# A change to a kernel

A Trainium2 kernel in Tile. Each change is traced through the code before it is run; then its result is given, and at the end why.

## The inputs

From the reference program:

~~~python
kernel_name = 'mk_conv_attn_hybrid_d4_conv_nchw256_acf0f1'
~~~

The reference program's inputs, by name, type and shape:

~~~text
x: float32 [2, 256, 56, 56]
L0_conv_qkv_w: float32 [768, 256]
L0_conv_qkv_b: float32 [768]
L0_conv_proj_w: float32 [256, 256]
L0_conv_proj_b: float32 [256]
L0_conv_relative_bias: float32 [169, 8]
L1_conv_W: float32 [256, 4]
L1_conv_b: float32 [256]
L2_attn_norm_w: float32 [6, 256]
L2_attn_in_proj_w: float32 [6, 256, 1024]
L2_attn_conv_w: float32 [6, 512, 4]
L2_attn_conv_b: float32 [6, 512]
L2_attn_x_proj_w: float32 [6, 512, 48]
L2_attn_dt_proj_w: float32 [6, 16, 512]
L2_attn_dt_proj_b: float32 [6, 512]
L2_attn_A_log: float32 [6, 512, 16]
L2_attn_D: float32 [6, 512]
L2_attn_out_proj_w: float32 [6, 512, 256]
L2_attn_norm_f_w: float32 [256]
L2_ffn_attention_mask: float32 [8, 1, 1, 4096]
L2_ffn_wr: float32 [256, 1]
L2_ffn_br: float32 [1]
L2_ffn_w1: float32 [256, 1024]
L2_ffn_b1: float32 [1024]
L2_ffn_w2: float32 [1024, 256]
L2_ffn_b2: float32 [256]
L3_attn_fc_w: float32 [256, 256]
L3_attn_fc_b: float32 [256]
L3_attn_score_w: float32 [256]
L3_ffn_router_w: float32 [8, 256]
L3_ffn_w1: float32 [8, 256, 256]
L3_ffn_b1: float32 [8, 256]
L3_ffn_w2: float32 [8, 256, 256]
L3_ffn_b2: float32 [8, 256]
~~~

## The kernel

This version passes the check below. Parts that the changes do not touch are left out, as marked.

~~~python
import heapq
from collections import deque
from contextlib import ExitStack
import numpy as np
import concourse.bass as bass
import concourse.tile as tile
from concourse import mybir
from concourse.masks import make_identity
from concourse._compat import with_exitstack
F32 = mybir.dt.float32
I32 = mybir.dt.int32
U32 = mybir.dt.uint32
AF = mybir.ActivationFunctionType
ALU = mybir.AluOpType
AX = mybir.AxisListType
PSUM = bass.MemoryType.PSUM
DRAM = bass.MemoryType.DRAM
P = 128
B = 2
C = 256
HW = 56
S = HW * HW
# ... lines 23 to 25 left out
WS = 7
LW = HW - WS + 1
KK = WS * WS
QI = HW - 6
QS = HW + 16
QE = QS - QI
HD = 32
DI = 512
NB = DI // P
# ... lines 35 to 37 left out
MT = 448
MCH = S // MT
MTG = 112
BIG, TINY, CAP = 1e30, 1e-27, 40.0
TK = 112
NTK = S // TK
KEEP = S // 2 - 1
FH = 1024
NE = 8
GT = 4 * TK
NG = S // GT
NF = (KEEP + TK) // TK
NQ = (2 * S + NE * (P - 1)) // P
V_L = 94
V_B1, V_FCB, V_SCORE, V_BR, V_T = 0, 8, 10, 12, 13
def chunk(c, n=NT):
    return slice(c * n, (c + 1) * n)
# ... lines 55 to 62 left out
    def take(tile, h, main):
        s = h - 3 if 3 <= h < HW - 3 else QI + (h if h < 3 else h - (HW - 6))
        if not main or (tile, s) in used:
            s = HW
            while (tile, s) in used:
                s += 1
        assert s < QS
        used.add((tile, s))
        return s
# ... lines 72 to 98 left out
def conv_phase(tc: tile.TileContext, table, I, t1_d, r_d):
    nc = tc.nc
    CT = 448
    NC = S // CT
    CR = CT // HW
    KT = 2 * HW
    GT = 7
    NG = HW // GT
    GS = GT * QS
    scale = HD**-0.5
    ends, ctx = ExitStack(), ExitStack()
    ep = ends.enter_context(tc.tile_pool(name="cv_end", bufs=1, side="right"))
    pmm = ends.enter_context(tc.tile_pool(name="cv_pmm", bufs=2, space=PSUM, side="right"))
    pout = ends.enter_context(tc.tile_pool(name="cv_pout", bufs=2, space=PSUM, side="right"))
    dp = ends.enter_context(tc.tile_pool(name="cv_dram", bufs=1, space=DRAM))
    cp = ctx.enter_context(tc.tile_pool(name="cv_const", bufs=1))
    twop = ctx.enter_context(tc.tile_pool(name="cv_two", bufs=2))
    wp = ctx.enter_context(tc.tile_pool(name="cv_work", bufs=2))
# ... lines 117 to 125 left out
    free = xg[0].rearrange("p k s -> p (k s)")
    free = [free[:, chunk(n, 2 * CT)].rearrange("p (k s) -> p k s", k=2) for n in range(7)]
    free += [ep.tile([P, 2, CT], F32, name=f"xo{n}") for n in range(3)]
    def load(b):
        for j in range(0, S, 2 * CT):
            z = min(j + 2 * CT, S)
            for k in range(2):
                nc.sync.dma_start(xg[b][:, k, HW + j : HW + z], x_v[b, :, k, j:z])
# ... lines 134 to 140 left out
    vec = ep.tile([P, 8], F32, name="vec")
# ... lines 142 to 157 left out
    def position():
        for i in range(S // (2 * TK)):
            pp = mm()
# ... lines 161 to 172 left out
    def normalise(b):
        x = xg[b]
        st = [wp.tile([P, NC, 6], F32, name=f"st{k}") for k in range(2)]
# ... lines 176 to 179 left out
        mv, gm, rs = [], [], []
        for k in range(2):
            mv.append(wp.tile([P, 2], F32, name=f"mv{k}"))
# ... lines 183 to 187 left out
        for k in range(2):
            gm.append(wp.tile([P, 1], F32, name=f"gm{k}"))
# ... lines 190 to 198 left out
        for k in range(2):
            rs.append(wp.tile([P, 1], F32, name=f"rs{k}"))
# ... lines 201 to 211 left out
    def project(b, i, j, f):
        ps = mm()[:, :CT]
# ... lines 214 to 220 left out
        nc.scalar.activation(
            to, ps, AF.Identity, bias=vec[:, 2 * i + f : 2 * i + f + 1],
            scale=scale if i == 0 else 1.0,
# ... lines 224 to 229 left out
    runs, seconds = [[] for _ in range(HW)], []
    seen = {}
    for tile_, s, h, w, _ in sorted(key_plan(), key=lambda e: (e[2], e[3], e[1] >= HW)):
# ... lines 233 to 238 left out
        if a:
            w0, n, at0, step = a[-1]
# ... lines 241 to 245 left out
    turn = [0]
    def move(pairs):
        for to, of in pairs:
            (nc.vector.tensor_copy, nc.gpsimd.tensor_copy)[turn[0] % 2](to, of)
            turn[0] += 1
    def places(h):
        for w, n, at, step in runs[h]:
# ... lines 253 to 289 left out
        ps = pout.tile([P, 512], F32, name="po")[:, :CT]
# ... lines 291 to 295 left out
    def wide(t):
# ... lines 297 to 299 left out
        ps = mean(xo)
# ... lines 301 to 305 left out
        ps = mean(sq)
# ... lines 307 to 338 left out
    tables, values, outs, scored = {}, {}, {}, {}
# ... lines 340 to 357 left out
        ps = mm()[:KT].rearrange("p (n c) -> p n c", n=2)
# ... lines 359 to 371 left out
        ps = psc.tile([P, 2, 512], F32, name="ps")
# ... lines 373 to 387 left out
        scored[n, f, p] = ps
    def weigh(n, f, p):
        _, mk, bm = tables[n]
# ... lines 391 to 396 left out
        scored[n, f, p] = at
    def apply(n, f, p):
        g = n % NG
        at = scored.pop((n, f, p))
        if p == 0:
            outs[n, f] = pout.tile([P, 512], F32, name="po")
        po = outs[n, f]
        for r in range(GT):
            for i in range(2):
                hd = p + 2 * i
                nc.tensor.matmul(
                    po[chunk(hd, HD), chunk(r, QS)],
                    lhsT=values[n][:, r, f * P + hd * HD : f * P + (hd + 1) * HD],
                    rhs=at[:, i, chunk(r, QS)], start=True, stop=True,
                    tile_position=(0, HD * hd),
                )
        if p == 1:
            nc.scalar.copy(
                sk[:, f, g * GT : (g + 1) * GT, :],
                outs.pop((n, f))[:, :GS].rearrange("p (t s) -> p t s", s=QS),
            )
# ... lines 418 to 431 left out
        for _ in side:
# ... lines 433 to 438 left out
    for _ in range(9):
        next(embedding)
    for n, _ in enumerate(normalise(0)):
        if n >= 2 * NC:
            next(embedding, None)
    for _ in embedding:
# ... lines 445 to 456 left out
    for i in range(4):
        value_part(NG, i)
    next(first)
    for j in range(NC):
        keys(1, j)
        for _ in range(5):
            next(first)
        for f in range(2):
            project(1, 0, j, f)
        spread(j)
    for _ in first:
        pass
# ... lines 469 to 480 stand in the diff
    wtp = pool("mb_weights")
    one = pool("mb_one")
    pmm = pool("mb_pmm", space=PSUM)
    pac = pool("mb_pac", space=PSUM)
    dp = ctx.enter_context(tc.tile_pool(name="mb_dram", bufs=2, space=DRAM))
    starting = ExitStack()
    pearly = starting.enter_context(
        tc.tile_pool(name="mb_early", bufs=2, space=PSUM, reuse_waits="tile")
    )
    ident = cp.tile([P, P], F32, name="mb_ident")
    make_identity(nc, ident)
    mean_w = ones_column(nc, cp, 1.0 / C, "mb_mean_w")
    eps = ones_column(nc, cp, 1e-5, "mb_eps")
    one_col = ones_column(nc, cp, 1.0, "one_col")
    cap = ones_column(nc, cp, CAP, "cap")
    sum_w = cp.tile([P, HD], F32, name="sum_w")
    nc.sync.dma_start(sum_w, I["sum_w"])
    normf = cp.tile([P, 2], F32, name="normf")
    nc.sync.dma_start(normf, I["normf_vec"])
    t1_v = t1_d.rearrange("b (k p) s -> b p k s", p=P)
    t2_v = t2_d.rearrange("b (k p) s -> b p k s", p=P)
    res = cp.tile([P, 2, S], F32, name="res")
    bcs = [cp.tile([P, 8, T + 4], F32, name="bc0")[:, :, 2:]]
    nc.gpsimd.memset(bcs[0][:, :, T:], 0.0)
    dtrs, dturs = [], []
    def wide(t):
        return t.unsqueeze(1).to_broadcast([P, 2, t.shape[-1]])
    early = [True]
    def mm(what=None, d=0):
        if early[0]:
            return pearly.tile([P, 512], F32, name="early")
        ps = pmm.tile([P, 512], F32, name="mm", tag="mm")
# ... lines 513 to 519 left out
    def load_layer(layer):
        vec = wtp.tile([P, V_L], F32, name="vec", bufs=2)
# ... lines 522 to 530 left out
        L = dict(
# ... lines 532 to 551 left out
    M = {"dt": cp.tile([P, NB, T + 4], F32, name="dt")[:, :, 3 : T + 3]}
    us = [cp.tile([P, T + 3], F32, name=f"u{n}") for n in range(2)]
    hzs = [cp.tile([P, 2 * NB, T], F32, name="hz0")]
# ... lines 555 to 565 left out
        ps = M["mm"] = mm(what, d)[:, :T]
# ... lines 567 to 580 left out
        ps = M["mm"] = mm("u_convolve", d)[:, :T]
# ... lines 582 to 605 left out
        ps = M["mm"] = mm("x_project")[: DTR + 2 * DS, :T]
# ... lines 607 to 623 left out
        ps = M["mm"] = mm("dt_project", d)[:, :T]
        nc.tensor.matmul(ps, lhsT=w_dt[:, chunk(d, P)], rhs=xd, start=True, stop=True)
    def dt_keep(j, d):
        L = layer_of(j + 1)
# ... lines 628 to 636 left out
        ps = M["mm"] = mm()[:, :T]
        nc.tensor.matmul(ps, lhsT=ident, rhs=M["dt"][:, d, :], start=True, stop=False)
        nc.tensor.matmul(ps, lhsT=ident, rhs=over[d], start=False, stop=True)
# ... lines 640 to 654 left out
        ps = M["mm"] = mm("n_squares" if key == "n" else None)
# ... lines 656 to 661 left out
    def root(key):
        rs = M[key] = one.tile([MTG, ng], F32, name="rs" + key)
        table.exp()
        nc.scalar.activation(rs, M["mm"][:MTG, :ng], AF.Ln, bias=eps[:MTG])
        nc.scalar.activation(rs, rs, AF.Exp, scale=-0.5)
    def spread(key):
        rs, ps = M[key], mm("n_spread" if key == "n" else None)
# ... lines 669 to 687 left out
        ps = M["mm"] = mm("y_project", k)[:, :T]
# ... lines 689 to 693 left out
        nc.tensor.matmul(ps, lhsT=ident, rhs=residual(j - 1)[:, k, :], start=False, stop=True)
    def y_keep(j, k):
        nc.scalar.copy(residual(j - 1)[:, k, :], M["mm"])
    A = {}
    def f_load(j):
        A["t1"] = M["t1"]
        nc.sync.dma_start(A["t1"], t1_v[A["b"], :, :, chunk(A["c"], T)])
    def l_squares(j):
        squares(res[:, :, chunk(A["c"], T)], "s")
    def l_weighted(j):
        A["o"] = one.tile([P, 2, T], F32, name="o", tag="sq")
        weighted(A["o"], res[:, :, chunk(A["c"], T)], M["mm"], normf)
    def l_out(j):
        nc.gpsimd.tensor_tensor(A["t1"], A["t1"], A["o"], ALU.add)
# ... lines 708 to 710 left out
    def s_root(j):
        root("s")
    def s_spread(j):
# ... lines 714 to 729 left out
    layers, QS, X, D, acc = {}, {}, {}, {}, {}
# ... lines 731 to 735 left out
    def decays(i):
        j, s, k, ng, pr = at(i)
        L, dtr = layers[chunks[j][:2]], QS[j][k][0]
        da = M["da"].tile([P, 1024], F32, name="da")
        table.exp()
        D[i] = da[:, 512 - R : 512 + R]
        for g in range(2):
            col = (4 * k + 2 * pr + g) * 4 + ng
            nc.scalar.activation(
                D[i][:, chunk(g, R)], dtr[:, 2 * pr + g, :], AF.Exp,
                scale=L["am"][:, col : col + 1],
# ... lines 747 to 750 left out
    def inputs(i):
        j, s, k, ng, pr = at(i)
        Q = QS[j]
        X[i] = M["x"].tile([P, 2 * R], F32, name="x")
# ... lines 755 to 773 left out
    def gather(i):
        j, s, k, ng, pr = at(i)
        L, Q = layers[chunks[j][:2]], QS[j]
# ... lines 777 to 802 left out
    def load(j):
        QS[j + 2] = {}
        b, layer, c = chunks[j + 2]
        if (b, layer) not in layers:
            loading[j] = load_layer(layer)
            layers[b, layer] = next(loading[j])
# ... lines 809 to 826 left out
        for _ in loading.pop(j, ()):
            pass
    places = {
# ... lines 830 to 884 left out
    n, nj = len(chunks) * ns, len(chunks)
    events = []
    def put(place, what, *args):
        events.append((place, len(events), what, args))
    def spare(j, b, c):
        def begin(_):
            A.update(b=b, c=c)
        put(j * ns + min(last.values()) - 0.001, begin, j)
        for what, place in last.items():
            put(j * ns + place, what, j)
# ... lines 895 to 901 left out
            put(i + -0.3413, fetch, i)
    for j in range(-2, nj + 1):
        for (what, *args), place in places.items():
            target = {"y": j - 1, "n": j + 2, "l": j + 2}.get(what.__name__[0], j + 1)
            if 0 <= target < nj:
                put(j * ns + place, what, j, *args)
    for j in range(-2, nj):
        for n in range(9):
            put(j * ns + places[load_rest,] - 0.45 * (n + 1), load_more, j)
    for j in range(nj):
# ... lines 912 to 919 stand in the diff
    def go_on():
        for _ in conv:
            pass
# ... lines 923 to 930 stand in the diff
        )
# ... lines 932 to 938 stand in the diff
            nc.gpsimd.memset(dturs[n][:, :, T:], 0.0)
        nc.gpsimd.memset(bcs[1][:, :, T:], 0.0)
    begin()
    parts = 46
    for n in range(parts):
        put(-62.0 + n * 54.0 / parts, next, conv, None)
# ... lines 945 to 950 stand in the diff
        self.heap, self.busy, self.free, self.parked, self.flags = [], {}, {}, {}, set()
    def push(self, at, process, value=None):
        heapq.heappush(self.heap, (at, self.count, process, value))
        self.count += 1
    def own(self, name, tiles):
        self.free[name] = deque(tiles)
    def give(self, name, tile):
        if self.parked.get(name):
            self.push(self.now, self.parked[name].popleft(), tile)
        else:
            self.free[name].append(tile)
    def done(self, *flag):
        self.flags.add(flag)
        for process in self.parked.pop(flag, ()):
            self.push(self.now, process)
    def start(self, *processes):
        for process in processes:
            self.push(self.now, process)
    def run(self):
        while self.heap:
            self.now, _, process, value = heapq.heappop(self.heap)
            while True:
                try:
                    what, arg = process.send(value)
                except StopIteration:
                    break
                value = None
                if what == "take":
                    if not self.free[arg]:
                        self.parked.setdefault(arg, deque()).append(process)
                        break
                    value = self.free[arg].popleft()
                elif what == "need":
                    if arg not in self.flags:
                        self.parked.setdefault(arg, deque()).append(process)
                        break
                else:
                    at = self.now + arg
                    if what != "wait":
                        at = self.busy[what] = max(self.now, self.busy.get(what, 0.0)) + arg
                    self.push(at + 0.1, process)
# ... lines 992 to 1003 stand in the diff
        return cp.tile(shape, dtype, name=name)
    def load(shape, name, src):
        t = fixed(shape, name)
        nc.sync.dma_start(t, src)
# ... lines 1008 to 1066 stand in the diff
    def col(i):
        return vec[:, i : i + 1]
    def four(g):
        return slice(4 * g, 4 * g + 4)
    def move(which, dst, src):
        if which == "ACT":
            nc.scalar.copy(dst, src)
        else:
            nc.vector.tensor_copy(dst, src)
        return which, 0.65
    def turn(dst, src, n, engines=("ACT", "DVE")):
        for k in range(2):
            ps = yield take("turn")
            for i in range(n):
                nc.tensor.transpose(ps[:, chunk(i, TK)], src(i)[:, chunk(k, P)], ident[:TK, :TK])
            yield "PE", 0.2 * n
            yield move(engines[k], dst[:, k, : n * TK], ps[:, : n * TK])
# ... lines 1084 to 1097 stand in the diff
        )
    def apply(b, g, dst):
        for n, i in enumerate(range(4 * g, 4 * g + 4)):
            nc.vector.tensor_scalar(
                dst[:, n, :], t[b][:, i, :], mv[b][:, i, 0:1], rs[b][:, i : i + 1],
                ALU.subtract, ALU.mult,
            )
        yield "DVE", 1.6
    def add_own(b, g):
        for i in range(4 * g, 4 * g + 4):
            nc.scalar.activation(
# ... lines 1109 to 1115 stand in the diff
        )
    def rows_of(d, b, g):
        return d[b][chunk(g, GT), :].rearrange("(n p) c -> p n c", p=TK)
    def fetch(dst, src, index, bound):
        nc.gpsimd.indirect_dma_start(
# ... lines 1121 to 1134 stand in the diff
                for k in range(2):
                    nc.tensor.transpose(
                        ps[:TK, i * C + k * P : i * C + k * P + P],
                        x[:, k, chunk(2 * n + i, TK)], ident,
                    )
            yield "PE", 0.8
            yield move(
                "ACT", t[b][:, 4 * g + 2 * n : 4 * g + 2 * n + 2, :],
# ... lines 1143 to 1169 stand in the diff
    whole = fixed([TK, NTK], "sm_whole", I32)
    base, digit, left, count = [fixed([TK, 1], f"sm_{n}") for n in ("base", "dg", "left", "cnt")]
    keep = fixed([TK, 1], "sm_keep")
    nc.vector.memset(keep, float(KEEP))
    cand = fixed([TK, 15], "cand")
    reached = fixed([TK, 15], "reached")
    def total(n, src, ps):
        nc.tensor.matmul(ps[:TK, :n], lhsT=ones, rhs=src, start=True, stop=True)
        return "PE", 0.4
    def radix(key, left):
        nc.vector.memset(base, 0.0)
        junk = yield take("pair")
        cmp = junk[:TK].rearrange("p n c -> p (n c)")[:, : 15 * NTK].rearrange(
            "p (d i) -> p d i", d=15
        )
        ps = yield take("mid")
        for d in (4096.0, 256.0, 16.0, 1.0):
            nc.vector.tensor_scalar(cand, places[:, 1:16], d, base, ALU.mult, ALU.add)
            nc.vector.tensor_tensor(
                cmp, key.unsqueeze(1).to_broadcast([TK, 15, NTK]),
                cand.unsqueeze(2).to_broadcast([TK, 15, NTK]), ALU.is_ge,
            )
            nc.vector.tensor_reduce(reached, cmp, AX.X, ALU.add)
            yield "DVE", 1.3
            yield total(15, reached, ps)
            nc.vector.tensor_scalar(
                cand, ps[:TK, :15], left, 0.0, ALU.is_ge, ALU.add, accum_out=digit
            )
            nc.vector.scalar_tensor_tensor(base, digit, d, base, ALU.mult, ALU.add)
            yield "DVE", 0.4
        flow.give("mid", ps)
        flow.give("pair", junk)
    def prefix(dst, mask, n):
        ps = yield take("mid")
# ... lines 1204 to 1219 left out
    def invert(ps, row, column, nr, nc_, first, last):
        for q in range(4):
            a = yield take("chan")
            h = yield take("chan")
# ... lines 1224 to 1226 left out
            own = h[:TK].rearrange("p k s -> p (k s)")[:, : 7 * nc_].rearrange(
# ... lines 1228 to 1230 left out
            nc.vector.tensor_tensor(
                one, places[:, :nr].unsqueeze(1).to_broadcast([TK, 7, nr]),
                row[:, s].unsqueeze(2).to_broadcast([TK, 7, nr]), ALU.is_equal,
            )
            nc.vector.tensor_tensor(
                own, places[:, :nc_].unsqueeze(1).to_broadcast([TK, 7, nc_]),
                column[:, s].unsqueeze(2).to_broadcast([TK, 7, nc_]), ALU.is_equal,
            )
            nc.vector.tensor_tensor(
                own, own, token[:, s].unsqueeze(2).to_broadcast([TK, 7, nc_]), ALU.mult
            )
            yield "DVE", 2.0
            for i in range(7):
                nc.tensor.matmul(
                    ps[:nr, :nc_], lhsT=one[:, i, :], rhs=own[:, i, :],
                    start=(first and q == 0 and i == 0), stop=(last and q == 3 and i == 6),
                )
            yield "PE", 2.6
            flow.give("chan", a)
# ... lines 1250 to 1256 stand in the diff
        bits = score[b].bitcast(I32)
        nc.vector.tensor_single_scalar(whole, bits, 16, ALU.logical_shift_right)
        nc.vector.tensor_copy(hi, whole)
        nc.vector.tensor_single_scalar(whole, bits, 65535, ALU.bitwise_and)
        nc.vector.tensor_copy(lo, whole)
        nc.vector.tensor_scalar(neg, hi, 32768.0, 0.0, ALU.is_ge, ALU.add)
        for key, flip in ((hi, 32767.0), (lo, 65535.0)):
            nc.vector.scalar_tensor_tensor(gt, neg, -2.0, key, ALU.mult, ALU.mult)
            nc.vector.tensor_tensor(key, key, gt, ALU.add)
            nc.vector.scalar_tensor_tensor(key, neg, flip, key, ALU.mult, ALU.add)
        nc.vector.tensor_scalar(hi, hi, 32768.0, 0.0, ALU.add, ALU.add)
        yield "DVE", 1.5
        yield from radix(hi, keep)
        nc.vector.tensor_scalar(gt, hi, base, 0.0, ALU.is_gt, ALU.add, accum_out=count)
        nc.vector.tensor_scalar(eq, hi, base, 0.0, ALU.is_equal, ALU.add)
        nc.vector.scalar_tensor_tensor(lo, lo, 1.0, eq, ALU.add, ALU.mult)
        nc.vector.tensor_scalar(lo, lo, -1.0, 0.0, ALU.add, ALU.add)
        yield "DVE", 0.6
        ps = yield take("mid")
        yield total(1, count, ps)
        nc.vector.tensor_tensor(left, keep, ps[:TK, :1], ALU.subtract)
        flow.give("mid", ps)
        yield from radix(lo, left)
        nc.vector.tensor_scalar(eq, lo, base, 0.0, ALU.is_gt, ALU.add, accum_out=count)
        nc.vector.tensor_tensor(gt, gt, eq, ALU.add)
        nc.vector.tensor_scalar(eq, lo, base, 0.0, ALU.is_equal, ALU.add)
        yield "DVE", 0.5
        ps = yield take("mid")
        yield total(1, count, ps)
        nc.vector.tensor_tensor(left, left, ps[:TK, :1], ALU.subtract)
        flow.give("mid", ps)
        ps, each = yield from prefix(place, eq, 1)
        yield exclusive(place, ps, each, 1)
        nc.vector.scalar_tensor_tensor(eq, place, left, eq, ALU.is_lt, ALU.mult)
        nc.vector.tensor_tensor(gt, gt, eq, ALU.add)
        ps, each = yield from prefix(place, gt, 1)
        yield exclusive(place, ps, each, 1)
        nc.vector.scalar_tensor_tensor(
            place, place, -float(KEEP + 1), gt, ALU.add, ALU.mult
        )
        nc.vector.tensor_scalar(place, place, float(KEEP + 1), 0.0, ALU.add, ALU.add)
        nc.vector.tensor_copy(slots[b][:, 2, :], place)
        nc.vector.memset(high, 0.0)
        for q in range(1, NF + 1):
            nc.vector.scalar_tensor_tensor(
                high, place, float(q * TK), high, ALU.is_ge, ALU.add
            )
        nc.vector.scalar_tensor_tensor(lo, high, -float(TK), place, ALU.mult, ALU.add)
        yield "DVE", 2.0
        ps = yield take("mid")
        yield from invert(ps, lo, high, TK, NF, True, True)
        nc.vector.tensor_copy(pick[b][:TK, NQ:], ps[:TK, :NF])
        yield "DVE", 0.2
        flow.give("mid", ps)
        flow.done("selected", b)
    loaded = {}
# ... lines 1313 to 1318 stand in the diff
            yield fetch(x[:TK, i, :], x_d[b], pick[b][:TK, q : q + 1], S)
        yield "wait", 2.0
        xt = yield take("chan")
        yield from turn(xt, lambda i: x[:TK, i, :], n)
        flow.give("rows", x)
        loaded[b, c] = xt
        flow.done("loaded", b, c)
    def dense(b):
        for c in range(-(-NF // 4)):
            n = min(4, NF - 4 * c)
            yield need("loaded", b, c)
            xt = loaded.pop((b, c))
            py = []
            for _ in range(2):
                ps = yield take("sum")
                py.append(ps)
            hids = {}
            for j in range(FH // P + 2):
                if j < FH // P:
                    ps = yield take("mid")
                    for k in range(2):
                        nc.tensor.matmul(
                            ps[:, : n * TK], lhsT=w1[:, k, chunk(j, P)], rhs=xt[:, k, : n * TK],
                            start=(k == 0), stop=(k == 1),
                        )
                    yield "PE", 0.4 * n
                    hids[j] = yield take("hid")
                    nc.scalar.activation(
                        hids[j][:, : n * TK], ps[:, : n * TK], AF.Gelu_apprx_tanh,
                        bias=col(V_B1 + j),
                    )
                    flow.give("mid", ps)
                if j > 1:
                    h = hids.pop(j - 2)
                    for i in range(n):
                        nc.tensor.matmul(
                            py[i // 2][:TK, chunk(i % 2, C)], lhsT=h[:, chunk(i, TK)],
                            rhs=w2[:, j - 2, :], start=(j == 2 and i % 2 == 0),
                            stop=(j == FH // P + 1), skip_group_check=True,
                        )
                    yield "PE", 0.48 * n
                    flow.give("hid", h)
            flow.give("chan", xt)
            flow.start(dense_out(b, c, n, py))
    def dense_out(b, c, n, py):
        y = yield take("rows")
        for i in range(n):
            nc.vector.tensor_tensor(
                y[:TK, i, :], py[i // 2][:TK, chunk(i % 2, C)], fb2, ALU.add
            )
        yield "DVE", 0.4 * n
        for ps in py:
            flow.give("sum", ps)
        nc.sync.dma_start(
            y_d[b][4 * c * TK : 4 * c * TK + n * TK, :].rearrange("(n p) c -> p n c", p=TK),
            y[:TK, :n, :],
        )
        yield "wait", 2.0
        flow.give("rows", y)
        flow.done("dense", b, c)
# ... lines 1379 to 1384 stand in the diff
            yield fetch(y[:TK, n, :], y_d[b], slots[b][:, 2, i : i + 1], KEEP + 2)
        yield "wait", 2.0
        for n in range(4):
            i = 4 * g + n
            add_times(b, i, y[:TK, n, :], score[b][:, i : i + 1])
        yield "DVE", 1.6
        flow.give("rows", y)
        yield from attend(b, g)
    def attend(b, g):
        s = four(g)
        yield from norm(b, g)
        if b == 0:
            h = h0[:, s, :]
        else:
            x = yield take("rows")
            h = x[:TK]
        yield from apply(b, g, h)
        ht = yield take("chan")
        yield from turn(ht, lambda i: h[:, i, :], 4)
        q = yield take("query")
        for f in range(2):
            ps = yield take("mid")
            for k in range(2):
                nc.tensor.matmul(
                    ps[:, :GT], lhsT=wfc[:, k, chunk(f, P)], rhs=ht[:, k, :],
                    start=(k == 0), stop=(k == 1),
                )
            yield "PE", 1.6
            nc.scalar.activation(q[:, f, :], ps[:, :GT], AF.Tanh, bias=col(V_FCB + f))
# ... lines 1414 to 1416 left out
        ps = yield take("mid")
# ... lines 1418 to 1450 left out
    def route(b, g):
# ... lines 1452 to 1458 left out
        ps = yield take("mid")
# ... lines 1460 to 1467 left out
        lgs, rk, shape = lg[b][:, s, :], rank[b][:, s, :], [TK, 4, NE, NE]
# ... lines 1469 to 1473 left out
        own = lgs.unsqueeze(3).to_broadcast(shape)
        junk = yield take("pair")
# ... lines 1476 to 1508 left out
        for _ in range(2):
# ... lines 1510 to 1522 left out
        ps, each = yield from prefix(lists[6], lists[5], NE)
# ... lines 1524 to 1545 left out
        ps = yield take("mid")
# ... lines 1547 to 1565 left out
        ps = yield take("mid")
# ... lines 1567 to 1595 left out
    def expert_load(b, n):
# ... lines 1597 to 1600 left out
        yield "wait", 2.0
        ps = yield take("turn")
# ... lines 1603 to 1611 left out
    def expert(b, n):
# ... lines 1613 to 1622 left out
        def layer(ps, x, w):
            for i in range(2):
                own = w[:, bass.ds(at[i], 1), :, :].rearrange("p e k o -> p (e k) o")
# ... lines 1626 to 1631 left out
        ps = yield take("mid")
        yield layer(ps, xt, mw1)
        flow.give("hid", xt)
        h = yield take("pair")
        yield move("DVE", h.rearrange("p n c -> p (n c)"), ps)
        flow.give("mid", ps)
        ps = yield take("turn")
        for i in range(2):
            for k in range(2):
                nc.tensor.transpose(ps[:, chunk(2 * i + k, P)], h[:, i, chunk(k, P)], ident)
        yield "PE", 0.9
        flow.give("pair", h)
        ht = yield take("deep")
        for i in range(2):
            for k in range(2):
                s = chunk(2 * i + k, P)
                q = 2 * n + i
                nc.scalar.activation(ht[:, s], ps[:, s], AF.Gelu, bias=b1q[b][:, k, q : q + 1])
        yield "ACT", 1.2
        flow.give("turn", ps)
        ps = yield take("sum")
        yield layer(ps, ht, mw2)
        flow.give("deep", ht)
        z = yield take("out")
        yield move("ACT", z.rearrange("p n c -> p (n c)"), ps)
        flow.give("sum", ps)
        nc.sync.dma_start(
            z_d[b][chunk(n, 2 * P), :].rearrange("(i p) c -> p i c", p=P), z
        )
        yield "wait", 2.0
        flow.give("out", z)
        flow.done("expert", b, n)
    def combine(b, g):
# ... lines 1665 to 1670 stand in the diff
                i = 4 * g + n
                yield fetch(z[:TK, n, :], z_d[b], slots[b][:, c, i : i + 1], NQ * P)
            yield "wait", 2.0
# ... lines 1674 to 1706 stand in the diff
            nc.sync.dma_start(y_d[b][KEEP + 1 : KEEP + 2, :], blank[:1, 0, :])
            yield "wait", 3.0
            flow.give("pair", blank)
        nc.sync.dma_start(wfc, I["fc_wT"].rearrange("(k p) o -> p k o", p=P))
        nc.sync.dma_start(wrt, I["router_wT"].rearrange("(k p) e -> p k e", p=P))
        nc.sync.dma_start(mw1, I["moe_w1"].rearrange("e (k p) o -> p e k o", p=P))
        for c in range(-(-NF // 4)):
            yield need("dense", B - 1, c)
        for n in range(0, NE, 2):
            nc.sync.dma_start(
                mw2[:, n : n + 2], I["moe_w2"][n : n + 2].rearrange("e (k p) o -> p e k o", p=P)
            )
        yield "wait", 3.0
        flow.done("weights")
    def feed():
        for b in range(B):
            yield need("selected", b)
            for c in range(-(-NF // 4)):
                yield from dense_load(b, c)
    def dense_all():
        for b in range(B):
            yield from dense(b)
    def experts():
        yield need("weights")
        for b in range(B):
            yield need("sent", b)
            for n in range(NQ // 2):
                yield take("turn_of_expert")
                flow.start(expert_and(b, n))
    def expert_and(b, n):
        yield from expert(b, n)
        flow.give("turn_of_expert", n)
    flow.own("deep", [fixed([P, 512], f"deep{n}") for n in range(2)])
# ... lines 1740 to 1747 stand in the diff
    for b in range(B):
        flow.start(*[back(b, g) for g in range(NG)])
        flow.start(*[combine(b, g) for g in range(NG)])
    flow.run()
def layout(a):
    f = np.float32
    c = np.ascontiguousarray
    def cols(v):
        return np.asarray(v).reshape(-1, P).T
    out = {"x": a["x"]}
    out["pos"] = np.empty((5, HW, HW), f)
    line = np.arange(HW, dtype=f) / f(HW - 1)
# ... lines 1760 to 1763 left out
    out["gmat"] = np.kron(np.eye(P // 8, dtype=f), np.full((8, 8), 0.125, f))
    out["sum_w"] = np.tile(np.eye(HD, dtype=f), (4, 1))
    table = np.asarray(a["L0_conv_relative_bias"]).reshape(13, 13, 2, 2, 2)
    table = table.transpose(2, 4, 3, 0, 1).reshape(4, 2, 13, 13)
# ... lines 1768 to 1771 left out
    for t, s, h, w, keys in key_plan():
        bh = min(h, 3) if h < HW - 3 else h - (HW - WS)
        bw = min(w, 3) if w < HW - 3 else w - (HW - WS)
        own = table[:, :, bh : bh + WS, bw : bw + WS].reshape(4, 2, KK)
# ... lines 1776 to 1786 left out
    own = table[:, :, 3 : 3 + WS, 3 : 3 + WS].reshape(4, 2, KK)
# ... lines 1788 to 1828 left out
    out["before8"] = np.tril(np.ones((NE, NE), f), -1)
    out["count"] = np.arange(P, dtype=f)
    out["token"] = np.arange(S, dtype=f).reshape(NTK, TK).T
    out["wr_row"] = np.asarray(a["L2_ffn_wr"]).reshape(C)
    out["ffn_b2"] = a["L2_ffn_b2"]
    out["moe_b1"] = a["L3_ffn_b1"]
    out["ffn_w1"] = a["L2_ffn_w1"]
    out["ffn_w2"] = a["L2_ffn_w2"]
# ... lines 1837 to 1840 left out
    out["moe_b2"] = a["L3_ffn_b2"]
    return {k: c(v) for k, v in out.items()}
def kernel(**inputs):
    import concourse.bacc as bacc
    from concourse.bass_utils import run_bass_kernel_spmd
    arrays = layout({k: np.asarray(v) for k, v in inputs.items()})
    nc = bacc.Bacc("TRN2", target_bir_lowering=False, num_devices=1)
    I = {
        k: nc.dram_tensor(f"in_{k}", v.shape, mybir.dt.from_np(v.dtype), kind="ExternalInput").ap()
        for k, v in arrays.items()
    }
    out = nc.dram_tensor("out", (B, C, HW, HW), F32, kind="ExternalOutput").ap()
    with tile.TileContext(nc) as tc, tc.tile_pool(name="tokens", bufs=1, space=DRAM) as dp:
        t1_d = dp.tile([B, C, S], F32, name="t1_d")
        t2_d = dp.tile([B, C, S], F32, name="t2_d")
        r_d = [
            [dp.tile([P, 2, MT], F32, name=f"r_d{b}{c}") for c in range(MCH)] for b in range(B)
        ]
# ... lines 1859 to 1865 stand in the diff
~~~

## The check

Each version is built for the chip and then run in the instruction-level simulator with its race detector on. The run must end, and the outputs must be finite and agree with the reference within bounds. A version can fail by a data race, a semaphore race, a deadlock, NaN or inf, wrong values, a read of memory that it has not written, or a refusal by the build. The simulator fills memory that was never written with NaN and refuses most reads of bytes that still belong to an earlier tile. Tile gives a tile its slot at its first write; tiles of one tag take their slots in the order in which the code first writes them, while other ready work may be reordered; a deadlock over slots is found when the kernel is built. The race detector takes semaphore waits and drains, with what follows from them, as order. Queue order serves between TensorE's matmuls and transposes, except in the row-tile case below; on another engine it does not order a compute instruction's write after an earlier compute instruction's read, whatever the distance. It also counts as data races, when nothing orders them, two engines on one PSUM bank and 32-partition quadrant, reads included; two matmuls from different row tiles of one tiling mode into one bank and quadrant; and two Pool instructions in which different Q7 cores both read or both write the same 16 partitions, the cores being counted from each operand's start partition. A wait on an engine's compute instruction covers its earlier compute instructions. Most reads of SBUF or PSUM bytes last written under another tensor's name are refused, padding included.

## Change 1, to the kernel above

~~~diff
--- before.py
+++ after.py
@@ -469,12 +469,12 @@
     attend(1, iter(()))
     ctx.close()
     return ends, finish(1)
-@with_exitstack
-def mamba_phase(ctx: ExitStack, tc: tile.TileContext, table, I, t1_d, t2_d, r_d, ends, conv):
+def mamba_phase(tc: tile.TileContext, table, I, t1_d, t2_d, r_d, ends, conv):
     nc = tc.nc
     T, R = MT, MT + 3
-    def pool(name, bufs=1, **where):
-        return ctx.enter_context(
+    ctx, right = ExitStack(), ExitStack()
+    def pool(name, bufs=1, on=ctx, **where):
+        return on.enter_context(
             tc.tile_pool(name=name, bufs=bufs, reuse_waits="tile", **where)
         )
     cp = pool("mb_const")
@@ -912,8 +912,7 @@
         b, layer, c = chunks[j]
         if j > 1 and chunks[j - 2][1] == NL - 1:
             spare(j, chunks[j - 2][0], chunks[j - 2][2])
-    for c in (MCH - 2, MCH - 1):
-        spare(nj + 4 + c, B - 1, c)
+    spare(nj - 0.59, B - 1, MCH - 2)
     def begin():
         for c in range(MCH):
             nc.sync.dma_start(res[:, :, chunk(c, T)], r_d[0][c])
@@ -923,8 +922,8 @@
         starting.close()
         ends.close()
         early[0] = False
-        rp = pool("mb_right", side="right")
-        M["da"] = pool("mb_pda", 3, space=PSUM)
+        rp = pool("mb_right", on=right, side="right")
+        M["da"] = pool("mb_pda", 3, on=right, space=PSUM)
         dtrs.extend(rp.tile([P, 4, R], F32, name=f"dtr{n}") for n in range(2))
         dturs.extend(
             rp.tile([P, 4, T + 4], F32, name=f"dtur{n}")[:, :, 1:R] for n in range(2)
@@ -932,7 +931,7 @@
         bcs.append(rp.tile([P, 8, T + 4], F32, name="bc1")[:, :, 2:])
         hzs.append(rp.tile([P, 2 * NB, T], F32, name="hz1"))
         M["t1"] = rp.tile([P, 2, T], F32, name="t1")
-        M["x"] = pool("mb_x", 11, side="right")
+        M["x"] = pool("mb_x", 11, on=right, side="right")
         for n in range(2):
             nc.gpsimd.memset(dtrs[n][:, :, 0:1], BIG)
             nc.gpsimd.memset(dtrs[n][:, :, T + 1 :], 0.0)
@@ -945,6 +944,16 @@
     put(-7.4, go_on)
     for _, _, what, args in sorted(events, key=lambda e: e[:2]):
         what(*args)
+    def rest():
+        M["t1"] = hzs[0][:, :2, :]
+        A.update(b=B - 1, c=MCH - 1)
+        f_load(nj)
+        for step in (l_squares, s_root, s_spread, l_weighted, l_out):
+            step(nj)
+            yield "wait", 2.4
+        ctx.close()
+    right.close()
+    return rest()
 class Flow:
     def __init__(self):
         self.now, self.count = 0.0, 0
@@ -992,12 +1001,12 @@
                     break
         assert not any(self.parked.values()), self.parked
 @with_exitstack
-def tail_phase(ctx: ExitStack, tc: tile.TileContext, I, t2_d, out):
+def tail_phase(ctx: ExitStack, tc: tile.TileContext, I, t2_d, out, rest):
     nc = tc.nc
-    cp = ctx.enter_context(tc.tile_pool(name="tl_const", bufs=1, reuse_waits="tile"))
-    pp = ctx.enter_context(
-        tc.tile_pool(name="tl_psum", bufs=1, space=PSUM, reuse_waits="tile")
-    )
+    def pool(name, **where):
+        return ctx.enter_context(tc.tile_pool(name=name, bufs=1, reuse_waits="tile", **where))
+    cp = pool("tl_first", side="right")
+    pp = pool("tl_psum", space=PSUM, side="right")
     dp = ctx.enter_context(tc.tile_pool(name="tl_dram", bufs=1, space=DRAM))
     flow = Flow()
     def fixed(shape, name, dtype=F32):
@@ -1008,59 +1017,38 @@
         return t
     t2_v = t2_d.rearrange("b (k p) s -> b p k s", p=P)
     out_v = out.rearrange("b (k p) h w -> b p k (h w)", p=P)
+    h0 = fixed([P, NTK, C], "h0")
+    head = h0.rearrange("p i c -> p (i c)")
+    head = [
+        head[:, chunk(g, 2 * GT)].rearrange("p (k s) -> p k s", k=2) for g in range(NG)
+    ]
+    h0 = h0[:TK]
+    for g in range(NG):
+        nc.sync.dma_start(head[g], t2_v[0, :, :, chunk(g, GT)])
     flow.own("chan", [fixed([P, 2, GT], f"chan{n}") for n in range(4)])
-    flow.own("query", [fixed([P, 2, GT], f"query{n}") for n in range(2)])
-    flow.own("rows", [fixed([P, 4, C], f"rows{n}") for n in range(6)])
-    flow.own("hid", [fixed([P, 512], f"hid{n}") for n in range(4)])
-    flow.own("pair", [fixed([P, 2, C], f"pair{n}") for n in range(5)])
-    for name, n in (("turn", 3), ("mid", 3), ("sum", 2)):
-        flow.own(name, [pp.tile([P, 512], F32, name=f"{name}{i}") for i in range(n)])
+    flow.own("rows", [fixed([P, 4, C], f"rows{n}") for n in range(4)])
+    for name in ("turn", "mid"):
+        flow.own(name, [pp.tile([P, 512], F32, name=f"{name}{i}") for i in range(3)])
     def take(name):
         return "take", name
     def need(*flag):
         return "need", flag
-    head = [flow.free["chan"].popleft() for g in range(2)]
-    for g in range(2):
-        nc.sync.dma_start(head[g], t2_v[0, :, :, chunk(g, GT)])
     ident = fixed([P, P], "tl_ident")
     make_identity(nc, ident)
     half = fixed([TK, 1], "tl_half")
     nc.gpsimd.memset(half, -0.5)
-    ones = fixed([TK, TK], "ones")
-    nc.vector.memset(ones, 1.0)
     vec = load([P, V_T], "vec", I["tail_vec"])
     wr = load([TK, C], "wr", I["wr_row"].unsqueeze(0).to_broadcast([TK, C]))
-    earlier = load([TK, TK], "earlier", I["earlier"])
-    places = load([TK, P], "places", I["count"].unsqueeze(0).to_broadcast([TK, P]))
-    token = load([TK, NTK], "token", I["token"])
-    before8 = load([TK, NE, NE], "before8", I["before8"].unsqueeze(0).to_broadcast([TK, NE, NE]))
-    mb1 = load([NE, C], "mb1", I["moe_b1"])
-    mb2 = load([NE, C], "mb2", I["moe_b2"])
-    fb2 = load([TK, C], "fb2", I["ffn_b2"].unsqueeze(0).to_broadcast([TK, C]))
-    wide = fixed([P, 2 * 2 * FH], "wide")
-    w1 = wide[:, : 2 * FH].rearrange("p (k o) -> p k o", k=2)
-    w2 = wide[:, 2 * FH :].rearrange("p (j o) -> p j o", o=C)
-    mw2 = wide.rearrange("p (e k o) -> p e k o", e=NE, k=2)
-    mw1 = fixed([P, NE, 2, C], "mw1")
-    wfc = fixed([P, 2, C], "wfc")
-    wrt = fixed([P, 2, NE], "wrt")
-    runs = fixed([TK, NE, NTK], "runs")
-    nc.gpsimd.memset(runs, 1.0)
-    nc.gpsimd.memset(runs[:, :, 0:1], 0.0)
-    def per_batch(shape, name, dtype=F32):
-        return [fixed(shape, f"{name}_{b}", dtype) for b in range(B)]
-    t = per_batch([TK, NTK, C], "t")
-    h0 = fixed([TK, NTK, C], "h0")
+    wr_sum = fixed([TK, 1], "wr_sum")
+    nc.vector.tensor_reduce(wr_sum, wr, AX.X, ALU.add)
     st = [fixed([TK, 6], f"st{n}") for n in range(8)]
-    mv = per_batch([TK, NTK, 2], "mv")
-    rs, up, off, score = [per_batch([TK, NTK], n) for n in ("rs", "up", "off", "score")]
-    e = fixed([TK, 2, NTK], "e")
-    lg, rank = [per_batch([TK, NTK, NE], n) for n in ("lg", "rank")]
-    slots = per_batch([TK, 3, NTK], "slots", U32)
-    gates = per_batch([TK, 2, NTK], "gates")
-    pick = per_batch([P, NQ + NF], "pick", U32)
-    who = per_batch([1, NQ], "who", I32)
-    b1q = per_batch([P, 2, NQ], "b1q")
+    def of_batch(b):
+        mv.append(fixed([TK, NTK, 2], f"mv_{b}"))
+        for n, l in (("rs", rs), ("up", up), ("off", off), ("score", score)):
+            l.append(fixed([TK, NTK], f"{n}_{b}"))
+        t.append(fixed([TK, NTK, C], f"t_{b}"))
+    t, mv, rs, up, off, score = [], [], [], [], [], []
+    of_batch(0)
     x_d, m_d = [[dp.tile([S, C], F32, name=f"{n}_d{b}") for b in range(B)] for n in "xm"]
     y_d = [dp.tile([KEEP + 2, C], F32, name=f"y_d{b}") for b in range(B)]
     z_d = [dp.tile([NQ * P, C], F32, name=f"z_d{b}") for b in range(B)]
@@ -1084,14 +1072,16 @@
             flow.give("turn", ps)
     def norm(b, g):
         s = four(g)
-        for i in range(4 * g, 4 * g + 4):
-            nc.vector.bn_stats(st[i % 8], t[b][:, i, :])
-        for i in range(4 * g, 4 * g + 4):
-            nc.vector.bn_aggr(mv[b][:, i, :], st[i % 8])
+        for n in range(4 * g, 4 * g + 4, 2):
+            for i in range(n, n + 2):
+                nc.vector.bn_stats(st[i % 8], t[b][:, i, :])
+            for i in range(n, n + 2):
+                nc.vector.bn_aggr(mv[b][:, i, :], st[i % 8])
+            yield "DVE", 1.1
         nc.vector.tensor_scalar(rs[b][:, s], mv[b][:, s, 1], 1e-5, 0.0, ALU.add, ALU.add)
-        yield "DVE", 2.2
+        yield "DVE", 0.2
         nc.gpsimd.tensor_tensor(rs[b][:, s], rs[b][:, s], half.to_broadcast([TK, 4]), ALU.pow)
-        yield "POOL", 0.6
+        yield "POOL", 1.1
         nc.vector.tensor_scalar(up[b][:, s], rs[b][:, s], 1.0, 0.0, ALU.add, ALU.add)
         nc.vector.scalar_tensor_tensor(
             off[b][:, s], mv[b][:, s, 0], -1.0, rs[b][:, s], ALU.mult, ALU.mult
@@ -1109,7 +1099,7 @@
                 t[b][:, i, :], t[b][:, i, :], AF.Identity,
                 scale=up[b][:, i : i + 1], bias=off[b][:, i : i + 1],
             )
-        yield "ACT", 1.8
+        yield "ACT", 2.4
     def add_times(b, i, src, factor):
         nc.vector.scalar_tensor_tensor(
             t[b][:, i, :], src, factor, t[b][:, i, :], ALU.mult, ALU.add
@@ -1121,14 +1111,20 @@
             dst, None, src, bass.IndirectOffsetOnAxis(index, 0),
             bounds_check=bound - 1, oob_is_err=False,
         )
-        return "POOL", 1.2
+        return "POOL", 1.05
+    early = {}
     def prepare(b, g):
-        if b == 0 and g < 2:
+        if b == 0:
             x = head[g]
         else:
-            x = yield take("chan")
-            nc.sync.dma_start(x, t2_v[b, :, :, chunk(g, GT)])
-            yield "wait", 4.0
+            yield need("prepared", 0, NG - 1)
+            if g:
+                yield need("scored", 1, g - 1)
+            x = early.pop(g, None)
+            if x is None:
+                x = yield take("chan")
+                nc.sync.dma_start(x, t2_v[b, :, :, chunk(g, GT)])
+                yield "wait", 4.0
         for n in range(2):
             ps = yield take("turn")
             for i in range(2):
@@ -1143,27 +1139,81 @@
                 ps[:TK].rearrange("p (n c) -> p n c", c=C),
             )
             flow.give("turn", ps)
-        flow.give("chan", x)
+        if b:
+            flow.give("chan", x)
         yield from norm(b, g)
+        s = four(g)
         x = yield take("rows")
-        yield from apply(b, g, x[:TK])
+        for n in range(0, 4, 2):
+            for i in range(4 * g + n, 4 * g + n + 2):
+                nc.vector.scalar_tensor_tensor(
+                    x[:TK, i % 4, :], t[b][:, i, :], 1.0, wr, ALU.mult, ALU.mult,
+                    accum_out=score[b][:, i : i + 1],
+                )
+            yield "DVE", 1.1
+        sc = score[b][:, s]
+        nc.vector.scalar_tensor_tensor(
+            sc, mv[b][:, s, 0], wr_sum, sc, ALU.mult, ALU.subtract
+        )
+        nc.vector.scalar_tensor_tensor(sc, sc, -1.0, rs[b][:, s], ALU.mult, ALU.mult)
+        nc.vector.tensor_scalar(sc, sc, vec[:TK, V_BR : V_BR + 1], 0.0, ALU.add, ALU.add)
+        yield "DVE", 0.5
+        flow.done("scored", b, g)
+        for n, i in enumerate(range(4 * g, 4 * g + 4)):
+            nc.scalar.activation(
+                x[:TK, n, :], t[b][:, i, :], AF.Identity,
+                scale=rs[b][:, i : i + 1], bias=off[b][:, i : i + 1],
+            )
+        yield "ACT", 2.4
         nc.sync.dma_start(rows_of(x_d, b, g), x[:TK])
-        junk = yield take("pair")
-        for n in range(4):
-            i = 4 * g + n
-            nc.vector.scalar_tensor_tensor(
-                junk[:TK, 0, :], x[:TK, n, :], 1.0, wr, ALU.mult, ALU.mult,
-                accum_out=score[b][:, i : i + 1],
-            )
-        nc.vector.tensor_scalar(
-            score[b][:, four(g)], score[b][:, four(g)], vec[:TK, V_BR : V_BR + 1], 0.0,
-            ALU.add, ALU.add,
-        )
-        yield "DVE", 1.8
-        flow.give("pair", junk)
-        yield from add_own(b, g)
+        yield "wait", 2.5
         flow.give("rows", x)
         flow.done("prepared", b, g)
+    flow.start(rest, *[prepare(0, g) for g in range(NG)])
+    flow.run()
+    cp = pool("tl_const")
+    pb = pool("tl_psum2", space=PSUM)
+    for g in range(4):
+        early[g] = flow.free["chan"].popleft()
+        nc.sync.dma_start(early[g], t2_v[1, :, :, chunk(g, GT)])
+    of_batch(1)
+    flow.own("query", [fixed([P, 2, GT], f"query{n}") for n in range(1)])
+    for n in range(4, 6):
+        flow.give("rows", fixed([P, 4, C], f"rows{n}"))
+    flow.own("hid", [fixed([P, 512], f"hid{n}") for n in range(4)])
+    flow.own("pair", [fixed([P, 2, C], f"pair{n}") for n in range(5)])
+    flow.own("comb", [fixed([NE, GT], f"comb{n}") for n in range(2)])
+    flow.own("sum", [pb.tile([P, 512], F32, name=f"sum{i}") for i in range(2)])
+    ones = fixed([TK, TK], "ones")
+    nc.vector.memset(ones, 1.0)
+    earlier = load([TK, TK], "earlier", I["earlier"])
+    places = load([TK, P], "places", I["count"].unsqueeze(0).to_broadcast([TK, P]))
+    token = load([TK, NTK], "token", I["token"])
+    fb2 = load([TK, C], "fb2", I["ffn_b2"].unsqueeze(0).to_broadcast([TK, C]))
+    wide = fixed([P, 2 * 2 * FH], "wide")
+    w1 = wide[:, : 2 * FH].rearrange("p (k o) -> p k o", k=2)
+    w2 = wide[:, 2 * FH :].rearrange("p (j o) -> p j o", o=C)
+    mw2 = wide.rearrange("p (e k o) -> p e k o", e=NE, k=2)
+    nc.sync.dma_start(w1, I["ffn_w1"].rearrange("(k p) o -> p k o", p=P))
+    nc.sync.dma_start(w2, I["ffn_w2"].rearrange("(k p) o -> p k o", p=P))
+    before8 = load([TK, NE, NE], "before8", I["before8"].unsqueeze(0).to_broadcast([TK, NE, NE]))
+    mb1 = load([NE, C], "mb1", I["moe_b1"])
+    mb2 = load([NE, C], "mb2", I["moe_b2"])
+    mw1 = fixed([P, NE, 2, C], "mw1")
+    wfc = fixed([P, 2, C], "wfc")
+    wrt = fixed([P, 2, NE], "wrt")
+    runs = fixed([TK, NE, NTK], "runs")
+    nc.gpsimd.memset(runs, 1.0)
+    nc.gpsimd.memset(runs[:, :, 0:1], 0.0)
+    def per_batch(shape, name, dtype=F32):
+        return [fixed(shape, f"{name}_{b}", dtype) for b in range(B)]
+    e = fixed([TK, 2, NTK], "e")
+    lg, rank = [per_batch([TK, NTK, NE], n) for n in ("lg", "rank")]
+    slots = per_batch([TK, 3, NTK], "slots", U32)
+    gates = per_batch([TK, 2, NTK], "gates")
+    pick = per_batch([P, NQ + NF], "pick", U32)
+    who = per_batch([1, NQ], "who", I32)
+    b1q = per_batch([P, 2, NQ], "b1q")
     small = {
         n: fixed([TK, NTK], f"sm_{n}") for n in ("neg", "hi", "lo", "gt", "eq", "place", "high")
     }
@@ -1250,7 +1300,7 @@
             flow.give("chan", h)
     def select(b):
         for g in range(NG):
-            yield need("prepared", b, g)
+            yield need("scored", b, g)
         if b:
             yield need("selected", 0)
         neg, hi, lo, gt, eq, place, high = small.values()
@@ -1313,6 +1363,10 @@
     def dense_load(b, c):
         n = min(4, NF - 4 * c)
         yield need("selected", b)
+        for g in range(NG):
+            yield need("prepared", b, g)
+        if b and c:
+            yield need("routed", 0, (0, 0, 3, 5)[c])
         x = yield take("rows")
         for i in range(n):
             q = NQ + 4 * c + i
@@ -1379,6 +1433,7 @@
     def back(b, g):
         for c in range(-(-NF // 4)):
             yield need("dense", b, c)
+        yield from add_own(b, g)
         y = yield take("rows")
         for n in range(4):
             i = 4 * g + n
@@ -1665,6 +1720,13 @@
         yield need("weighed", b)
         for n in range(NQ // 2):
             yield need("expert", b, n)
+        comb = yield take("comb")
+        ps = yield take("mid")
+        for n in range(4):
+            nc.tensor.transpose(ps[:NE, chunk(n, TK)], lg[b][:, 4 * g + n, :], ident[:TK, :TK])
+        yield "PE", 0.8
+        yield move("ACT", comb, ps[:NE, :GT])
+        flow.give("mid", ps)
         for c in range(2):
             z = yield take("rows")
             for n in range(4):
@@ -1674,33 +1736,28 @@
             for n in range(4):
                 i = 4 * g + n
                 add_times(b, i, z[:TK, n, :], gates[b][:, c, i : i + 1])
-            yield "DVE", 1.6
+            yield "DVE", 2.0
             flow.give("rows", z)
-        ps = yield take("mid")
-        for n in range(4):
-            nc.tensor.transpose(ps[:NE, chunk(n, TK)], lg[b][:, 4 * g + n, :], ident[:TK, :TK])
-        yield "PE", 0.8
-        comb = yield take("hid")
-        yield move("DVE", comb[:NE, :GT], ps[:NE, :GT])
-        flow.give("mid", ps)
         o = yield take("chan")
-        yield from turn(o, lambda i: t[b][:, 4 * g + i, :], 4, ("ACT", "ACT"))
         for k in range(2):
             ps = yield take("mid")
             nc.tensor.matmul(
-                ps[:, :GT], lhsT=mb2[:, chunk(k, P)], rhs=comb[:NE, :GT], start=True, stop=True
-            )
-            yield "PE", 0.8
-            nc.vector.tensor_tensor(o[:, k, :], o[:, k, :], ps[:, :GT], ALU.add)
-            yield "DVE", 0.6
+                ps[:, :GT], lhsT=mb2[:, chunk(k, P)], rhs=comb,
+                start=True, stop=False, skip_group_check=True,
+            )
+            for n in range(4):
+                nc.tensor.matmul(
+                    ps[:, chunk(n, TK)], lhsT=t[b][:, 4 * g + n, chunk(k, P)],
+                    rhs=ident[:TK, :TK], start=False, stop=(n == 3), skip_group_check=True,
+                )
+            yield "PE", 1.8
+            yield move("ACT", o[:, k, :], ps[:, :GT])
             flow.give("mid", ps)
-        flow.give("hid", comb)
+        flow.give("comb", comb)
         nc.sync.dma_start(out_v[b, :, :, chunk(g, GT)], o)
         yield "wait", 3.0
         flow.give("chan", o)
     def weights():
-        nc.sync.dma_start(w1, I["ffn_w1"].rearrange("(k p) o -> p k o", p=P))
-        nc.sync.dma_start(w2, I["ffn_w2"].rearrange("(k p) o -> p k o", p=P))
         for b in range(B):
             blank = yield take("pair")
             nc.gpsimd.memset(blank[:1, 0, :], 0.0)
@@ -1740,8 +1797,9 @@
     flow.own("out", [fixed([P, 2, C], f"out{n}") for n in range(2)])
     flow.own("turn_of_expert", range(4))
     for b in range(B):
-        flow.start(*[prepare(b, g) for g in range(NG)])
-        if b == 0:
+        if b:
+            flow.start(*[prepare(b, g) for g in range(NG)])
+        else:
             flow.start(weights())
         flow.start(select(b), dispatch(b))
     flow.start(feed(), dense_all(), experts())
@@ -1859,7 +1917,7 @@
         with tc.manual_schedule():
             table = Tables(nc)
             left = conv_phase(tc, table, I, t1_d, r_d)
-            mamba_phase(tc, table, I, t1_d, t2_d, r_d, *left)
-            tail_phase(tc, I, t2_d, out)
+            rest = mamba_phase(tc, table, I, t1_d, t2_d, r_d, *left)
+            tail_phase(tc, I, t2_d, out, rest)
     r = run_bass_kernel_spmd(nc, [{f"in_{k}": v for k, v in arrays.items()}], core_ids=[0])
     return r.results[0]["out"]
~~~

### Trace

1. Inventory, in diff order.
- `mamba_phase`: decorator dropped; pools split over `ctx` and `right`.
- Spares: two late ones become `spare(nj - 0.59, B - 1, MCH - 2)`.
- `mb_right`, `mb_pda`, `mb_x` go on `right`.
- New generator `rest()` does chunk MCH-1, using `hzs[0]` as t1.
- `tail_phase`: `tl_first` and `tl_psum` on the right; `h0` doubles as `head`; a first `flow.run()`, then `tl_const` and `tl_psum2`.
- `norm` in pairs; `prepare` gets a score formula, "scored" flags and `early` tiles; `add_own` moves to `back`.
- `dense_load` needs "prepared" and "routed"; `combine` adds in PSUM, tag "comb"; the `w1`/`w2` loads move out of `weights`.

2. Pool lifetimes. `right.close()` runs after every event; `ctx.close()` is the last statement of `rest`. Does `rest` touch a closed pool? `A["t1"] = M["t1"]` would have, but `M["t1"] = hzs[0][:, :2, :]` points at a `cp` tile of shape [P,8,448]. `l_weighted` takes `one.tile(... tag="sq")`, and `mm` takes `pmm`: both left, both open. `res`, `normf`, `eps` are in `cp`. Nothing printed in `rest` reaches `rp`.

3. Closing order. `mb_dram` closes under an open `tl_dram`. The printed base already closes `cv_dram` (in `ends`) after `mb_dram` was opened, so that order is exercised by code that runs. For SBUF and PSUM the new tail pools are on the right, so the left stack holds only the pools of `ctx` when it closes.

4. PSUM. `mb_pda` is 3 tiles of 1024 F32, 6 banks, so `pmm` plus `pac` hold at most 2. After `right.close()`, `tl_psum` takes turn 3 + mid 3 = 6: 8 at most. `tl_psum2` takes 2 after `ctx.close()`. Fits.

5. SBUF while the mamba left pools live. Old right side: dtr 14464, dtur 14464, bc1 14464, hz1 14336, t1 3584, x 11 × 3616 = 39776, in all 101088 bytes. `tl_first`: h0 28672, chan 14336, rows 16384, ident 512, half 32, vec 64, wr 1024, wr_sum 32, st 256, mv 224, four small 512, t_0 28672 = 90720. Smaller, so it fits where the other fitted.

6. SBUF later, padded to 32. `tl_const`: t_1 with its small ones 29408, query 3584, rows 8192, hid 8192, pair 10240, comb 3584 (63200); ones, earlier, places, token, fb2 2560 (65760); wide 16384, before8 256, mb1 and mb2 2048, mw1 16384 (100832); wfc, wrt, runs, e 3232 (104064); lg and rank 3584, slots 704, gates 448, pick 576, who 448, b1q 896 (110720); small 896, whole 128, base to keep 160, cand and reached 128 (112032); deep and out 8192 (120224). Sum 210944 of 212992, the limit taken as about 208 KiB. Against the passing code, one query (3584) goes, two combs (3584) come, `wr_sum` adds 32. Any tile made in unseen lines was there before. It holds.

7. `rest` values. `f_load` loads t1 for b=1, c=6 into hz0; squares, root, spread, weighted, out run with a single M["mm"], and no mamba event runs between. `table.exp()` and the Ln/Exp pair sit in one `root` call, so the `prepare` activations cannot split them. The t2 store sits in lines 708 to 710, left out. Head loads read batch 0 only; batch 1 loads come after the first `flow.run()`, so all of t2 is emitted by then.

8. The spare at nj-0.59. Could it clobber `A` of spare nj-1, or read `res` before `y_keep`? Spare nj-1 starts 0.41 of a period earlier. In period nj-1 only y events stay (targets j+1 and j+2 are ≥ nj), with y at j=nj for the last chunk. The `last` and `places` numbers are left out, so neither the overlap nor the M["mm"] collision can be shown. Open, and unproven.

9. Is the new score equal to the old? `accum_out` gives Σ t·wr; then mean·wr_sum − Σ; times −1 times rs: (Σ − mean·Σwr)·rs, then + V_BR. That is the dot of the normalised row with wr. `wr_sum` is written by `tensor_reduce` before. The scratch slices of `x` are later overwritten by ACT with t·rs+off, all four, before the x_d store. Equal up to rounding.

10. `add_own` in `back` reads `up` and `off` of the first `norm`; `attend` calls `norm` again only afterwards. dense reads x_d, not t. The value t + norm(t) + y·score is preserved. In `norm`, st[i % 8] is written and aggregated between two yields, so groups g and g+2 do not mix.

11. Flow, first run. `prepare(0,g)` takes turn (3) and rows (4), gives each back, and ends: no parked process remains. `head` slices are 7 × 896 = 6272 of 7168 columns of one tensor `h0`, so `attend` later rewrites the same name. Then all four chans are popped into `early`.

12. Flow, second run. chan is empty at first; `prepare(1,0)` uses early[0] and gives it back before it wants rows, likewise 1 to 3; g=4 takes a freed one, after scored(1,3). `invert` may hold a mid while waiting for chan, and `prepare` needs only turn, so chan comes back. `dense_load(1,1)` needs routed(0,0); the routes follow dense(0), already done by feed order. `done("routed", ...)` is in unseen lines. With query at 1, an attend holding it already has its chan; mid and turn holders return theirs.

13. `combine` in PSUM. Start=True with K=8 writes columns 0 to 447 on 128 partitions and sets their bits; four K=112 matmuls (t slice [112,128], ident [112,112]) add to columns 112n to 112n+111. The Trainium skill's PSUM page says a matmul without first_mm adds where the bit is set, so bias plus transpose results. Are K=8 and K=112 different row tiles? Both start at partition 0 and are not two positions of one tiling mode. ACT copies bank to `o` afterwards, ordered by tile dependencies. `comb` is [8,448], written wholly from ps[:8,:448].

14. `w1`/`w2` land in `wide` before `dense`; mw2 overwrites it only after need("dense", B-1, c). Names `cp`, `load`, `fixed` bind late, so the second pool is used.

15. Weighing: no printed line yields a fault. The riskiest new access is the spare's `res` read and shared M["mm"] at nj-0.59, whose offsets are unseen; only the dropping out of the n, l and j+1 events narrows it. If it fails, wrong values come first. The forecast is a pass.

Verdict before the run: it passes the check (chance of passing: 74 in 100).

### Result

The version passed the check.

## Why change 1 passed

A near version was refused by the build:

~~~text
ValueError: Not enough space for pool "tl_const" with 124.3125 kb per partition, max_allocated=0 in MemoryType.SB. There was 118.2802734375 kb per partition left
  Pool allocated at kernel.py:1007
  line 1922, in kernel: tail_phase(tc, I, t2_d, out, rest)
~~~

From that version to this one:

~~~diff
--- before.py
+++ after.py
@@ -1043,5 +1043,4 @@
     nc.vector.tensor_reduce(wr_sum, wr, AX.X, ALU.add)
     st = [fixed([TK, 6], f"st{n}") for n in range(8)]
-    junk = fixed([TK, C], "junk")
     def of_batch(b):
         mv.append(fixed([TK, NTK, 2], f"mv_{b}"))
@@ -1145,8 +1144,9 @@
         yield from norm(b, g)
         s = four(g)
+        x = yield take("rows")
         for n in range(0, 4, 2):
             for i in range(4 * g + n, 4 * g + n + 2):
                 nc.vector.scalar_tensor_tensor(
-                    junk, t[b][:, i, :], 1.0, wr, ALU.mult, ALU.mult,
+                    x[:TK, i % 4, :], t[b][:, i, :], 1.0, wr, ALU.mult, ALU.mult,
                     accum_out=score[b][:, i : i + 1],
                 )
@@ -1160,5 +1160,4 @@
         yield "DVE", 0.5
         flow.done("scored", b, g)
-        x = yield take("rows")
         for n, i in enumerate(range(4 * g, 4 * g + 4)):
             nc.scalar.activation(
@@ -1179,10 +1178,10 @@
         nc.sync.dma_start(early[g], t2_v[1, :, :, chunk(g, GT)])
     of_batch(1)
-    flow.own("query", [fixed([P, 2, GT], f"query{n}") for n in range(2)])
+    flow.own("query", [fixed([P, 2, GT], f"query{n}") for n in range(1)])
     for n in range(4, 6):
         flow.give("rows", fixed([P, 4, C], f"rows{n}"))
     flow.own("hid", [fixed([P, 512], f"hid{n}") for n in range(4)])
     flow.own("pair", [fixed([P, 2, C], f"pair{n}") for n in range(5)])
-    flow.own("comb", [fixed([NE, GT], f"comb{n}") for n in range(3)])
+    flow.own("comb", [fixed([NE, GT], f"comb{n}") for n in range(2)])
     flow.own("sum", [pb.tile([P, 512], F32, name=f"sum{i}") for i in range(2)])
     ones = fixed([TK, TK], "ones")
~~~

Space in SBUF was the tightest place. `tl_first` stays open on the right while `tl_const` takes what remains. In the near version the message gives 124.3125 kb wanted and 118.2802734375 kb left, so 6.03 kb too much.

Three differing places close it:
- `query{n}` in `range(1)` saves 3584 bytes.
- `comb{n}` in `range(2)` saves 1792 bytes.
- `junk` is gone from `tl_first`, so 1024 more bytes are left.

That makes 121920 bytes wanted against 122143 left, about 223 bytes free. The deciding rule comes from the message: a pool must fit in what the open pools leave.

`junk` could go because `x = yield take("rows")` now comes earlier. `x[:TK, i % 4, :]` serves as scratch, and the `AF.Identity` activations then rewrite all four slices before the store to `x_d`. Fewer queries and combs only make processes park; `ht` is taken before `query`, and `flow.give("comb", comb)` returns each comb.

The other risk, bias and transpose adding up in one bank of `combine`, is kept right by a single `start=True` matmul over all 448 columns, followed by `start=False` ones.

On a chip. No chip run of this version is shown, and a pass in the simulator leaves that open.

The trace in hindsight. Step 6 came nearest on the space question, by its net comparison with the passing code: 3584 less, 3584 more, 32 added; whether the passing code had those 32 bytes free was not shown there. Its absolute total is false: "(120224)" should be 121920 from the message, so 1696 bytes of unseen tiles are missing. "Sum 210944 of 212992" suggests 2048 bytes free, where about 223 remain. Step 13's accumulation reading stands, as do the buffer lifetimes of steps 2 and 3. The result settles step 8's open doubt about the spare at `nj - 0.59` in the simulator. Steps 7, 8 and 12 rested partly on left-out lines: the t2 store, the `places` numbers, `done("routed", ...)` and where `query` is given back. Step 12 is also wrong that `prepare` needs only turn before a chan comes back: `prepare(1, g)` for g from 1 waits at `need("scored", 1, g - 1)`, and group g - 1 sets that flag only after `x = yield take("rows")`, so only `early[0]` comes back without rows. Nor does feed order make dense(0) done: it only puts the loads of batch 0 before those of batch 1.

To carry over. When a change splits one pool into two that are open together, compare the tiles added and removed with the passing total, and treat an absolute sum that lacks unseen tiles as a lower bound only. Check also that borrowed scratch is fully rewritten before its real use.
